# A change to a kernel

A Trainium2 kernel in raw Bass. Each change is traced through the code before it is run; then its result is given, and at the end why.

## The inputs

The reference program's inputs, by name, type and shape:

~~~text
x: float32 [4, 512, 512]
ctx_512: float32 [4, 512, 128]
L0_xattn_q_norm_w: float32 [512]
L0_xattn_k_norm_w: float32 [128]
L0_xattn_w_out: float32 [512, 512]
L0_ffn_W_router: float32 [512, 8]
L0_ffn_W_gate: float32 [512, 1376]
L0_ffn_W_up: float32 [512, 1376]
L0_ffn_W_down: float32 [1376, 512]
L0_ffn_sA_gate: float32 [512, 8]
L0_ffn_sB_gate: float32 [8, 1376]
L0_ffn_sA_up: float32 [512, 8]
L0_ffn_sB_up: float32 [8, 1376]
L0_ffn_sA_down: float32 [1376, 8]
L0_ffn_sB_down: float32 [8, 512]
L0_ffn_A_gate: float32 [8, 512, 8]
L0_ffn_B_gate: float32 [8, 8, 1376]
L0_ffn_A_up: float32 [8, 512, 8]
L0_ffn_B_up: float32 [8, 8, 1376]
L0_ffn_A_down: float32 [8, 1376, 8]
L0_ffn_B_down: float32 [8, 8, 512]
L0_ffn_expert_bias: float32 [8]
L1_xattn_W_k: float32 [128, 128]
L1_xattn_b_k: float32 [128]
L1_xattn_ln_gamma: float32 [512]
L1_xattn_ln_beta: float32 [512]
L1_ffn_router_w: float32 [64, 512]
L1_ffn_w_gate: float32 [64, 512, 192]
L1_ffn_w_up: float32 [64, 512, 192]
L1_ffn_w_down: float32 [64, 192, 512]
~~~

## The kernel

This version passes the check below. Parts that the changes do not touch are left out, as marked.

~~~python
import concourse.bass as bass
from concourse import mybir
F32 = mybir.dt.float32
F32R = mybir.dt.float32r
BF16 = mybir.dt.bfloat16
U32 = mybir.dt.uint32
ALU = mybir.AluOpType
ACT = mybir.ActivationFunctionType
AX = mybir.AxisListType.X
P = 128
B, T, C = 4, 512, 512
NT = T // P
KC = C // P
H, G = 16, 4
HPG = H // G
# ... lines 16 to 21 left out
NF = -(-DFF // P)
# ... lines 23 to 27 left out
E1, K1, F1, CAP = 64, 8, 192, 128
FH = F1 // 2
NTOK = B * T
ROWS = NTOK + P
HROW = C + E1
ABSENT = -3.0e38
EPS_LN, EPS_RMS, EPS_SIM = 1e-5, 1e-5, 1e-6
class Chain:
    def __init__(self, engine, sem, per, base=0):
        self.engine, self.sem, self.per, self.base, self.n = engine, sem, per, base, 0
# ... lines 38 to 47 left out
    def end(self):
        assert self.n == self.per, (self.sem, self.n, self.per)
def build(nc, x, ctx_in, w, out, hx):
# ... lines 51 to 56 left out
        t = nc.alloc_sbuf_tensor_at(name, shape, dt, offset=place["at"])
# ... lines 58 to 62 left out
    PS = nc.alloc_psum_tensor("PS", [P, 8 * 512], F32)
    def bank(i, a=0, b=512, parts=P):
        return PS[0:parts, i * 512 + a:i * 512 + b]
    projected = PS[:, 0:2 * 512].rearrange("p (t c) -> p t c", t=NT)[:, :, 0:PJ]
    ident = sb("ident", [P, P])
    identb = sb("identb", [P, P], BF16)
    mask_qk = sb("mask_qk", [P, P], BF16)
    mask_kq = sb("mask_kq", [P, P], BF16)
    zrow = sb("zrow", [1, 512], BF16)
    dummy = sb("dummy", [P, 1])
    revt = sb("revt", [E1, T])
    KEYS = [sb(f"KEYS{i}", [E1, CAP + T]) for i in range(2)]
# ... lines 75 to 96 left out
    rw = sb("rw", [P, KC, E1])
    X = sb("X", [P, NT, C])
    XIN = sb("XIN", [P, NT, C])
# ... lines 100 to 106 left out
    XN = sb("XN", [P, NT, C])
# ... lines 108 to 118 left out
    HN = sb("HN", [P, NT, HROW])
    KS = sb("KS", [P, NT, P])
    QS = [sb(f"QS{n}", [P, NT, P]) for n in range(HPG)]
    KST = sb("KST", [P, T], F32R)
    QST = [sb(f"QST{n}", [P, T], F32R) for n in range(HPG)]
# ... lines 124 to 157 left out
    XTF = sb("XTF", [P, KC, T])
# ... lines 159 to 161 left out
    MK = sb("MK", [P, NT, E1])
# ... lines 163 to 179 left out
    def cols(g, width, at=0, n=None):
# ... lines 181 to 201 left out
    S = {n: sem(n) for n in names}
# ... lines 203 to 214 left out
    def list_round(dve, n, c):
        step = Chain(dve, S["list_dve"], 6, n * 6)
        for h in range(2):
            src, dst = KEYS[h], KEYS[1 - h]
# ... lines 219 to 224 left out
    MAX_UNITS = [(3, 0, 2, 0, 512), (3, 2, 2, 1024, 512), (2, 0, 2, 0, 512), (2, 2, 2, 1024, 512),
                 (1, 0, 4, 0, 256), (0, 0, 4, 1024, 128)]
    PROB_UNITS = [(0, n, 1) for n in range(HPG)] + [(1, n, 1) for n in range(HPG)] + [(2, 0, 2), (2, 2, 2), (3, 0, 4)]
    FIRST_STACKS = ((0, 4), (1, 6), (2, 7), (3, 4), (4, 6))
    ACT_STACKS, DVE_STACKS = 5 + 3 * (G - 1), 2 * (G - 1)
    MU, PU = len(MAX_UNITS), len(PROB_UNITS)
    with nc.Block() as block:
        @block.sync
        def _(sp):
            def load_batch(b):
# ... lines 235 to 237 left out
                sp.dma_start(XIN[:, :, :], rows(x_rows, NT)).then_inc(S["x_loaded"], 16)
            load_batch(0)
            for dst, src in ((cq, w["cos_q"]), (sq, w["sin_q"]), (ck, w["cos_k"]), (sk, w["sin_k"])):
                sp.dma_start(dst[:, :, :], src).then_inc(tables_loaded, 16)
            for dst, src, n in ((wq_bc, w["wq"], C), (wkn_bc, w["wkn"], CKV)):
                sp.dma_start(dst[:, :], bcast(src, n)).then_inc(tables_loaded, 16)
            for dst, src in CONSTANTS:
                sp.dma_start(dst[(slice(None),) * len(src.shape)], src).then_inc(setup_loaded, 16)
            sp.dma_start(bk_col[:, :], w["bk"].rearrange("(p a) -> p a", a=1)).then_inc(setup_loaded, 16)
            for dst, src, n in ((gam, w["gamma"], T), (bet, w["beta"], T), (ebias, w["ebias"], E0)):
                sp.dma_start(dst[:, :], bcast(src, n)).then_inc(setup_loaded, 16)
            sp.wait_ge(setup_dve, 1)
            sp.dma_start(hx[NTOK:ROWS, :], ZR[:, :]).then_inc(S["hx_stored"], 16)
            sp.dma_start(out[NTOK:ROWS, :], ZR[:, 0:C]).then_inc(S["out_stored"], 16)
            with sp.Fori(0, B) as b:
                sp.wait_ge(S["v_ready"], 1 + G * (b + 1))
                alone(sp, "sp")
                sp.wait_ge(S["x1_ready"], 1 + NT * (b + 1))
# ... lines 256 to 259 left out
                sp.dma_start(revt[:, :], w["revt"][:, bass.ds(b * T, T)]).then_inc(S["rev_loaded"], 16)
                def load_w(f, slot):
# ... lines 262 to 266 left out
                    sp.dma_start(WRAW[slot][:, :], w["ffn"][bass.ds(f * P, P), :]).then_inc(w_loaded[slot], 16)
# ... lines 268 to 271 left out
                sp.wait_ge(S["key_ready"], 1 + b + 1)
                alone(sp, "sp")
                sp.dma_start(rows(hx[bass.ds(b * T, T), :], NT), HN[:, :, :]).then_inc(S["hx_stored"], 16)
                sp.dma_start(rows(out[bass.ds(b * T, T), :], NT), X[:, :, :]).then_inc(S["out_stored"], 16)
            sp.wait_ge(S["hx_stored"], 16 * (B + 1))
            sp.wait_ge(S["out_stored"], 16 * (B + 1))
        @block.gpsimd
        def _(pool):
# ... lines 280 to 284 left out
            def front_power(fb, n):
                pool.wait_ge(S["f_in"], 1 + 2 * fb + n)
# ... lines 287 to 291 left out
            def front_q(fb, t):
                pool.wait_ge(S["qab_ready"], 1 + NT * fb + t + 1)
                if not isinstance(t, int):
                    alone(pool, "pool")
                pool.tensor_tensor(QR[:, row(t), :], QA.unsqueeze(1), QB.unsqueeze(1), ALU.add).then_inc(S["q_ready"], 1)
            gstep = Chain(pool, S["g_pool"], POOL_G)
            def stacks(gi, g):
                gstep.base, gstep.n = gi * POOL_G, 0
                pool.wait_ge(S["stack_T"], 1 + 5 * gi)
                kin = KR[:, :, cols(g, HD)].unsqueeze(2).broadcast_to([P, NT, 2, HD])
# ... lines 302 to 306 left out
                for n in range(HPG):
                    qin = QR[:, :, cols(g, P, n * HD, HD)].unsqueeze(2).broadcast_to([P, NT, 2, HD])
# ... lines 309 to 313 left out
            def values(gi, g):
# ... lines 315 to 317 left out
                pool.tensor_copy(diagonal, CTX[:, :, cols(g, HD)].unsqueeze(2).broadcast_to(
                    [P, NT, HPG, HD])).then_inc(S["v_ready"], 1)
            def first_group(fb):
                pool.wait_ge(S["q_ready"], 1 + NT * (fb + 1))
                pool.wait_ge(S["k_ready"], 1 + fb + 1)
                stacks(fb * G, 0)
                values(fb * G, 0)
# ... lines 325 to 329 left out
            with pool.Fori(0, B) as b:
# ... lines 331 to 351 left out
                def hidden(f, slot):
                    pool.wait_ge(S["hid_ready"], 1 + b * NF + f + 1)
                    pool.wait_ge(S["dn_ps"], 1 + b * NF + f - 1)
                    hid_split(slot)
                def hid_split(slot):
                    alone(pool, "pool")
                    pool.tensor_copy(HH[slot][:, :], HID[:, :]).then_inc(S["hh_ready"], 1)
                def hidden_tail(f, slot):
                    pool.wait_ge(S["hh_ready"], 1 + b * NF + f + 1)
                    pool.tensor_tensor(HL[slot][:, :], HID[:, :], HH[slot][:, :], ALU.subtract).then_inc(S["hl_ready"], 1)
# ... lines 362 to 383 left out
        def _(act):
            act.wait_ge(setup_loaded, SETUP_LOADED)
            for dst, src in ((woH, wo_raw), (acH, ac_raw), (sel, sel_raw)):
                act.activation(dst[:, :, :], src[:, :, :], ACT.Copy).then_inc(setup_act, 1)
            act.activation(bdH[:, :], bd_raw[:, :], ACT.Copy).then_inc(setup_act, 1)
            def first_group(fb):
                act.wait_ge(S["ctxT_ps"], 1 + fb + 1)
                act.activation(XN[:, 3, :], bank(5), ACT.Copy).then_inc(S["ctxT_sb"], 1)
                for item, bk in FIRST_STACKS:
                    if item == 3:
                        act.wait_ge(S["kvT_ps"], 1 + fb + 1)
                        act.activation(KVT[:, :], bank(5), ACT.Identity, bias=bk_col[:, 0:1]).then_inc(S["kv_act"], 1)
                    act.wait_ge(S["stack_T"], 1 + 5 * G * fb + item + 1)
                    act.activation(([KST] + QST)[item][:, :], bank(bk), ACT.Copy).then_inc(S["stack_sb_a"], 1)
                act.wait_ge(S["kv_ps"], 1 + fb + 1)
                act.activation(KV[:, :, :], bank(7).rearrange("p (t d) -> p t d", t=NT),
                               ACT.Copy).then_inc(S["kv_row"], 1)
            first_group(0)
            with act.Fori(0, B) as b:
                def stacks(gi):
                    for item, dst in ((0, KST), (1, QST[0]), (3, QST[2])):
                        act.wait_ge(S["stack_T"], 1 + 5 * gi + item + 1)
                        act.activation(dst[:, :], bank(item), ACT.Copy).then_inc(S["stack_sb_a"], 1)
                def probabilities(gi):
                    for u, (j, n0, nh) in enumerate(PROB_UNITS):
                        act.wait_ge(S["st_ps"], 1 + PU * gi + u + 1)
                        act.activation(PTj(j)[:, n0:n0 + nh, :], bank(4 + u % 2, 0, nh * (NT - j) * P).rearrange(
                            "p (n q) -> p n q", n=nh), ACT.Exp).then_inc(S["pt_ready"], 1)
                def unload(gi):
# ... lines 413 to 415 left out
                    act.activation(SUMS[hi, :], PS[hi, 6 * 512:7 * 512], ACT.Copy).then_inc(S["sums_sb"], 1)
                    act.activation(SUMS[lo, :], PS[lo, 7 * 512:8 * 512], ACT.Copy).then_inc(S["sums_sb"], 1)
                    act.wait_ge(S["o_ready"], 1 + gi)
                    act.activation(UN[lo, :], PS[lo, 6 * 512:7 * 512], ACT.Copy).then_inc(S["out_sb"], 1)
                    act.activation(UN[hi, :], PS[hi, 7 * 512:8 * 512], ACT.Copy).then_inc(S["out_sb"], 1)
                with act.Fori(0, G - 1) as g:
                    probabilities(b * G + g)
                    stacks(b * G + g + 1)
                    unload(b * G + g)
                probabilities(b * G + G - 1)
# ... lines 426 to 432 stand in the diff
                                   ACT.Copy).then_inc(S["xT_hi"], 1)
                act.wait_ge(S["pj_ps"], 1 + 2 * (b + 1))
                act.activation(r8[0][:, :, :], projected[:, :, 0:E0], ACT.Exp, scale=-1.0).then_inc(S["sig_ready"], 1)
                N0, N1 = NF // 2 + 1, NF // 2
                def wg_hi(f, slot, loads):
                    act.wait_ge(w_loaded[slot], 16 * loads)
                    act.activation(WHI[slot][:, 0:WD], WRAW[slot][:, 0:WD], ACT.Copy).then_inc(S["wg_hi"], 1)
                def wd_hi(slot):
                    act.activation(WHI[slot][:, WD:WCOLS], WRAW[slot][:, WD:WCOLS], ACT.Copy).then_inc(S["wd_hi"], 1)
# ... lines 442 to 445 left out
                def chunk(f, slot, next_loads):
                    if next_loads is not None:
                        act.wait_ge(S["up_ps"], 1 + b * NF + f)
                        wg_hi(f + 1, 1 - slot, next_loads)
                    if not (isinstance(f, int) and f < 2):
                        act.wait_ge(S["dn_ps"], 1 + b * NF + f - 1)
                    wd_hi(slot)
                    silu(f)
                wg_hi(0, 0, b * N0 + 1)
                for h in range(2):
                    act.wait_ge(S["lx_ps"], 1 + 2 * b + h + 1)
                    act.activation(LXH[:, h, :], bank(6 + h, parts=LR), ACT.Copy).then_inc(S["lx_hi"], 1)
                act.wait_ge(S["wxT_ps"], 1 + b + 1)
                act.activation(WXT[:, :], bank(3, parts=LR), ACT.Copy).then_inc(S["wxT_sb"], 1)
                chunk(0, 0, b * N1 + 1)
                with act.Fori(0, NF // 2 - 1) as i:
                    for d in (1, 2):
                        chunk(2 * i + d, d % 2, (b * N0 + i + 2) if d == 1 else (b * N1 + i + 2))
                chunk(NF - 2, 1, (b + 1) * N0)
# ... lines 465 to 470 stand in the diff
                                   ACT.Copy).then_inc(S["xT3_sb"], 1)
                act.wait_ge(S["o1_ps"], 1 + b + 1)
                act.activation(OT1[:, :], bank(4), ACT.Copy, scale=float(C) ** -0.5).then_inc(S["o1_sb"], 1)
# ... lines 474 to 478 left out
                for t in range(NT):
                    act.wait_ge(S["xT4_ps"], 1 + NT * b + t + 1)
                    act.activation(XTF[:, :, t * P:(t + 1) * P], bank(4 + t).rearrange("p (k q) -> p k q", k=KC),
                                   ACT.Copy).then_inc(S["xT4_sb"], 1)
# ... lines 483 to 486 left out
        def _(dve):
# ... lines 488 to 490 left out
            def sig(instruction, name, value):
                instruction.then_inc(S[name], 1)
                dve.wait_ge(S[name], 1 + value)
            def front_norms(fb):
                fstep.base, fstep.n = fb * KSTEPS["f_dve"], 0
                dve.wait_ge(S["ctx_loaded"], 16 * (fb + 1))
                dve.wait_ge(S["x_loaded"], 16 * (fb + 1))
                alone(dve, "dve")
                for i in range(2 * NT):
                    ins = dve.bn_stats(FST6[:, i, :], CTX[:, i, :] if i < NT else XIN[:, i - NT, :])
                    if i < 2 * NT - 1:
                        ins.then_inc(S["f_dve"], 1)
                        fstep.n += 1
                    else:
                        fstep(ins)
                for i in range(2 * NT):
                    alone(dve, "dve")
                    ins = dve.bn_aggr(FMV[:, i, :], FST6[:, i, :])
                    if i < 2 * NT - 1:
                        ins.then_inc(S["f_dve"], 1)
                        fstep.n += 1
                    else:
                        fstep(ins)
                fstep(dve.tensor_tensor(fscale[:, :], FMV[:, 0:NT, 0], FMV[:, 0:NT, 0], ALU.mult))
                fstep(dve.tensor_tensor(fscale[:, :], fscale[:, :], FMV[:, 0:NT, 1], ALU.add))
# ... lines 516 to 521 stand in the diff
                sig(dve.tensor_scalar(fvar2[:, :], fscale[:, :], EPS_RMS, None, ALU.add), "f_in", 2 * fb + 2)
                dve.wait_ge(S["f_out"], 1 + 2 * fb + 2)
                fstep(dve.tensor_tensor(fscale[:, :], finv[:, NT:2 * NT], fms[:, :], ALU.mult))
            def rotary(xm, qa, qb, tab_c, tab_s, last):
# ... lines 526 to 528 left out
                last(dve.tensor_tensor(hv(qb, ROT, HD), hv(xm, 0, ROT), hv(tab_s, ROT, HD), ALU.mult))
            def front_q(fb, t):
                if isinstance(t, int):
                    xt, sc, mn, tc, ts = XIN[:, t, :], fscale[:, t:t + 1], FMV[:, NT + t, 0:1], cosw[:, t, :], sinw[:, t, :]
                else:
                    xt, sc, mn = (XIN[:, bass.ds(t, 1), :].rearrange("p t c -> p (t c)"), fscale[:, bass.ds(t, 1)],
                                  FMV[:, bass.ds(NT + t, 1), 0])
                    tc, ts = (tab[:, bass.ds(t, 1), :].rearrange("p t c -> p (t c)") for tab in (cosw, sinw))
                dve.wait_ge(S["q_ready"], 1 + NT * fb + t)
                fstep(dve.tensor_scalar(XW, xt, mn, sc, ALU.subtract, ALU.mult))
                rotary(XW, QA, QB, tc, ts, lambda ins: sig(ins, "qab_ready", NT * fb + t + 1))
            def front_k(fb):
                dve.wait_ge(S["q_ready"], 1 + NT * (fb + 1))
                flat = lambda ap: ap.rearrange("p t c -> p (t c)")
                fstep(dve.tensor_tensor(XW.rearrange("p (t c) -> p t c", t=NT), CTX[:, :, :],
                                        finv[:, 0:NT].unsqueeze(2).broadcast_to([P, NT, CKV]), ALU.mult))
                rotary(XW, QA, QB, flat(cosk[:, :, :]), flat(sink[:, :, :]), fstep)
                sig(dve.tensor_tensor(flat(KR[:, :, :]), QA, QB, ALU.add), "k_ready", fb + 1)
            setup = Chain(dve, setup_dve, None)
            setup(dve.memset(ZR[:, :], 0.0))
            setup(dve.memset(zrow[:, :], 0.0))
            setup(dve.memset(mhalf[:, :], -0.5))
            setup(dve.memset(V8[:, :, :], 0.0))
            for n in range(HPG):
                c0 = n * P + (n * HD + P // 2) % P
                setup(dve.memset(V8[:, :, c0:c0 + HD], 1.0))
# ... lines 555 to 560 stand in the diff
                                                     (cosk, sink, wkn_bc, ck, sk, G)):
                    def heads(ap, a, b):
                        return ap.rearrange("p (h d) -> p h d", h=nh)[:, :, a:b]
                    def table(ap, a, b):
                        return ap[:, t, a:b].unsqueeze(1).broadcast_to([P, nh, b - a])
# ... lines 566 to 580 left out
            with dve.Fori(0, B) as b:
# ... lines 582 to 585 left out
                def stats(tile, make, name):
                    for t in range(NT + 1):
                        if t < NT:
                            make(t)
                        if t > 0:
                            dve.wait_ge(S[name], 1 + NT * b + t)
                            n = step.post(dve.bn_stats(ST6[:, t - 1, :], tile(t - 1)))
                    step.need(n)
                    alone(dve, "dve")
                    for t in range(NT):
                        n = step.post(dve.bn_aggr(MV[:, t, :], ST6[:, t, :]))
                    step.need(n)
# ... lines 598 to 607 stand in the diff
                    dve.wait_ge(S[ready], 1 + NT * (b + 1))
                step(dve.memset(NM2[:, :], 0.0))
                alone(dve, "dve")
                def maxima(gi):
                    for i, (t, n0, nh, at, width) in enumerate(MAX_UNITS):
                        dve.wait_ge(S["s_ps"], 1 + MU * gi + i + 1)
                        src = PS[:, at:at + nh * width].rearrange("p (n k) -> p n k", n=nh)[:, :, 0:(t + 1) * P]
                        dve.tensor_reduce(NM[:, t * HPG + n0:t * HPG + n0 + nh], src, AX, ALU.max,
                                          negate=True).then_inc(S["s_max"], 1)
                    dve.wait_ge(S["s_max"], 1 + MU * (gi + 1))
                    dve.wait_ge(S["mt_ps"], 1 + gi)
                    gstep(dve.tensor_copy(NM2[:, 0:16].bitcast(F32R), NM[:, :]))
                    sig(dve.tensor_tensor(NM2[:, 32:48], NM[:, :], NM2[:, 0:16], ALU.subtract), "nm_ready", gi + 1)
                    dve.wait_ge(S["mt_ps"], 1 + gi + 1)
                    sig(dve.tensor_tensor(RM[:, :].rearrange("p (t q) -> p t q", t=NT),
                                          bank(3, 0, P).unsqueeze(1).broadcast_to([P, NT, P]), blockmask[:, :, :],
                                          ALU.mult), "rm_ready", gi + 1)
                def normalise(gi, g):
# ... lines 626 to 631 left out
                    sig(dve.tensor_copy(RDB[:, :, :], RD[:, :].unsqueeze(2).broadcast_to([P, NT * HPG, HD])),
# ... lines 633 to 637 left out
                    sig(dve.tensor_tensor(OT[:, row(g), :], bank(1).unsqueeze(1), UN[:, :].unsqueeze(1), ALU.mult),
# ... lines 639 to 642 left out
                with dve.Fori(0, G - 1) as g:
# ... lines 644 to 646 left out
                    for i, (item, bk, dst) in enumerate(((2, 2, QST[1]), (4, 5, QST[3]))):
                        dve.wait_ge(S["stack_T"], 1 + 5 * (gi + 1) + item + 1)
                        sig(dve.tensor_copy(dst[:, :], bank(bk)), "stack_sb_d", DVE_STACKS * b + 2 * g + i + 1)
                    maxima(gi + 1)
                    normalise(gi, g)
                gstep.end()
                gstep.base, gstep.n = (b * G + G - 1) * DVE_G + 1, 0
                normalise(b * G + G - 1, G - 1)
# ... lines 655 to 665 stand in the diff
                    sig(dve.tensor_tensor(XTL[:, :, sl], bank(4 + t).rearrange("p (k q) -> p k q", k=KC),
                                          XTH[:, :, sl], ALU.subtract), "xT_lo", NT * b + t + 1)
                n = step.post(dve.memset(WX[:, :, 0:R0], 1.0 / R0))
                dve.wait_ge(S["sig_ready"], 1 + b + 1)
                step(dve.tensor_scalar(r8[1][:, :, :], r8[0][:, :, :], 1.0, None, ALU.add))
                step(dve.reciprocal(r8[0][:, :, :], r8[1][:, :, :]))
                step(dve.tensor_tensor(r8[1][:, :, :], r8[0][:, :, :],
                                       ebias[:, :].unsqueeze(1).broadcast_to([P, NT, E0]), ALU.add))
# ... lines 674 to 684 left out
                step(dve.tensor_reduce(sm[2][:, :], r8[2][:, :, :], AX, ALU.add))
                step(dve.tensor_scalar(sm[3][:, :], sm[2][:, :], 1e-8, float(R0), ALU.add, ALU.mult))
                step(dve.reciprocal(sm[2][:, :], sm[3][:, :]))
                step(dve.tensor_tensor(r8[3][:, :, :], r8[2][:, :, :],
                                       sm[2][:, :].unsqueeze(2).broadcast_to([P, NT, E0]), ALU.mult))
                step(dve.tensor_copy(WX[:, :, R0:LR].rearrange("p t (e r) -> p t e r", e=E0),
                                     r8[3][:, :, :].unsqueeze(3).broadcast_to([P, NT, E0, R0])))
                sig(dve.tensor_tensor(LG[:, :, :, :], projected[:, :, E0:PJ].rearrange("p t (h r) -> p t h r", h=2),
                                      WX[:, :, :].unsqueeze(2).broadcast_to([P, NT, 2, LR]), ALU.mult),
                    "lg_ready", b + 1)
                def w_rest(n, slot, a, z, hi, lo):
# ... lines 696 to 705 stand in the diff
                    sig(dve.tensor_tensor(HID[:, :], SIL[:, :], bank(1), ALU.mult), "hid_ready", b * NF + f + 1)
                w_rest(0, 0, 0, WD, "wg_hi", "wg_lo")
                for h in range(2):
                    dve.wait_ge(S["lx_hi"], 1 + 2 * b + h + 1)
# ... lines 710 to 717 stand in the diff
                    for d in (1, 2):
                        chunk(2 * i + d, d % 2)
                        list_round(dve, (NF // 2 - 1) * 2 * b + 2 * i + d - 1, 2 * i + d - 1)
# ... lines 721 to 723 left out
                chunk(NF - 2, 1)
# ... lines 725 to 727 left out
                chunk(NF - 1, 0, last=True)
                dve.wait_ge(S["ha_ps"], 1 + b + 1)
                dve.wait_ge(S["wxT_sb"], 1 + b + 1)
# ... lines 731 to 740 stand in the diff
                for t in range(NT):
                    scaled[t] = step.post(dve.scalar_tensor_tensor(
                        out=Y[:, t, :], in0=bank(t), scalar=MV[:, t, 0:1], in1=gam[:, :],
                        op0=ALU.subtract, op1=ALU.mult))
                inverse_root()
                for t in range(NT + 1):
                    if t < NT:
                        step.need(scaled[t])
                        shifted[t] = step.post(dve.scalar_tensor_tensor(
                            out=Y[:, t, :], in0=Y[:, t, :], scalar=sm[1][:, t:t + 1], in1=bet[:, :],
                            op0=ALU.mult, op1=ALU.add))
# ... lines 752 to 755 left out
                dve.wait_ge(S["e_ready"], 1 + NT * (b + 1))
                step(dve.reciprocal(sm[2][:, :], ssum[:, :]))
                def x3(t):
# ... lines 759 to 767 stand in the diff
                dve.wait_ge(S["lgt_exp"], 1 + b + 1)
                step(dve.tensor_reduce(sm[2][:, :], SC[:, :, :], AX, ALU.add))
                step(dve.reciprocal(sm[3][:, :], sm[2][:, :]))
                step(dve.tensor_tensor(SC[:, :, :], SC[:, :, :], sm[3][:, :].unsqueeze(2).broadcast_to([P, NT, E1]),
# ... lines 772 to 780 left out
                sig(dve.tensor_scalar(MK[:, :, :], SR[:, :, :], 0.0, None, ALU.is_lt), "mk_ready", b + 1)
                step(dve.tensor_tensor(SR[:, :, :], MK[:, :, :], SC[:, :, :], ALU.mult))
                step(dve.tensor_reduce(sm[2][:, :], SR[:, :, :], AX, ALU.add))
                step(dve.tensor_scalar(sm[3][:, :], sm[2][:, :], 1e-20, None, ALU.add))
                step(dve.reciprocal(sm[2][:, :], sm[3][:, :]))
                step(dve.tensor_tensor(HN[:, :, C:HROW], SR[:, :, :],
# ... lines 787 to 793 stand in the diff
        def _(pe):
            def three(dst, a, b_, first, last, **kw):
                pe.matmul(dst, a[0], b_[0], start=first, stop=False, **kw)
                pe.matmul(dst, a[0], b_[1], start=False, stop=False, **kw)
                return pe.matmul(dst, a[1], b_[0], start=False, stop=last, **kw)
            def stack_T(gi, items):
                for item, bk in items:
                    pe.wait_ge(S["stack_ready"], 1 + 5 * gi + item + 1)
# ... lines 802 to 807 stand in the diff
                    mm = pe.transpose(bank(5, t * P, (t + 1) * P), CTX[:, t, :], ident[:, :])
                mm.then_inc(S["ctxT_ps"], 1)
                if o1_read is not None:
                    pe.wait_ge(S["o1_sb"], o1_read)
                stack_T(fb * G, FIRST_STACKS[0:3])
                pe.wait_ge(S["ctxT_sb"], 1 + fb + 1)
                ctxT = XN[:, 3, :]
                pe.matmul(bank(5), wk[:, :], ctxT, start=True, stop=True).then_inc(S["kvT_ps"], 1)
                for i in (3, 4):
                    pe.wait_ge(S["stack_sb_a"], 1 + ACT_STACKS * fb + i - 2)
                    stack_T(fb * G, FIRST_STACKS[i:i + 1])
                pe.wait_ge(S["stack_sb_a"], 1 + ACT_STACKS * fb + 3)
                pe.wait_ge(S["kv_act"], 1 + fb + 1)
                for t in range(NT):
                    mm = pe.transpose(bank(7, t * P, (t + 1) * P), KVT[:, t * P:(t + 1) * P], ident[:, :])
# ... lines 823 to 846 stand in the diff
                    if "scores" in parts:
                        pe.wait_ge(S["pt_ready"], 1 + PU * gi + max(u - 1, 0))
                        masks((4 + u % 2) * 512, nh, n_q, 0, mask_kq)
                    for n in range(nh):
                        at = (4 + u % 2) * 512 + n * n_q
                        if "scores" in parts:
                            pe.matmul(PS[:, at:at + n_q], KST[:, j * P:(j + 1) * P], QST[n0 + n][:, j * P:T],
                                      start=False, stop=False, skip_group_check=True)
                        if "maxima" in parts:
                            mm = pe.matmul(PS[:, at:at + n_q], sel[:, n0 + n, :], RM[:, j * P:T], start=False,
                                           stop=True, skip_group_check=True)
                    if "maxima" in parts:
                        mm.then_inc(S["st_ps"], 1)
                def times_v(gi, *units):
                    for u in units:
                        j, n0, nh = PROB_UNITS[u]
# ... lines 863 to 868 left out
                        for n in range(n0, n0 + nh):
                            mm = pe.matmul(bank(6 + n // 2, j * P, T), V8[:, j, n * P:(n + 1) * P], PTj(j)[:, n, :],
                                           start=(j == 0 and n % 2 == 0), stop=(j == NT - 1), skip_group_check=True)
                        if u == PU - 1:
                            mm.then_inc(S["pv_ps"], 1)
                def divisors(gi, part):
                    if part == "sums":
                        pe.wait_ge(S["sums_sb"], 1 + 2 * (gi + 1))
                        for t in range(NT):
                            mm = pe.transpose(bank(0, t * P, (t + 1) * P), SUMS[:, t * P:(t + 1) * P], ident[:, :])
                        mm.then_inc(S["sums_T"], 1)
                    else:
                        pe.wait_ge(S["sums_inv"], 1 + gi + 1)
                        for t in range(NT):
                            mm = pe.matmul(bank(1, t * P, (t + 1) * P), RDB[:, t * HPG:(t + 1) * HPG, :].rearrange(
                                "p n d -> p (n d)"), ident[:, :], start=True, stop=True)
# ... lines 885 to 893 left out
                def group(gi, g, following):
# ... lines 895 to 915 left out
                    if following:
                        pe.wait_ge(S["stack_sb_a"], 1 + ACT_STACKS * b + 5 + 3 * (g + 1))
                        pe.wait_ge(S["stack_sb_d"], 1 + DVE_STACKS * b + 2 * (g + 1))
                        max_unit(gi + 1, 0)
                        max_unit(gi + 1, 1)
                        times_v(gi, 5)
                        max_unit(gi + 1, 2)
                        times_v(gi, 6)
                        max_unit(gi + 1, 3)
                        times_v(gi, 7)
                        max_unit(gi + 1, 4)
                        times_v(gi, 8)
                        max_unit(gi + 1, 5)
# ... lines 929 to 932 left out
                    else:
                        times_v(gi, 5, 6, 7, 8, 9, 10)
                        divisors(gi, "sums")
# ... lines 936 to 945 stand in the diff
                alone(pe, "pe")
                with pe.Fori(0, G - 1) as g:
                    group(b * G + g, g, True)
                group(b * G + G - 1, G - 1, False)
                for k0, k1 in ((0, KC - 1), (KC - 1, KC)):
# ... lines 951 to 954 left out
                    else:
                        pe.wait_ge(S["oT_last_lo"], 1 + b + 1)
# ... lines 957 to 964 stand in the diff
                    pe.wait_ge(S["xn_ready"], 1 + NT * b + t + 1)
                    for k in range(KC):
                        mm = pe.transpose(bank(4 + t, k * P, (k + 1) * P), XN[:, t, k * P:(k + 1) * P], ident[:, :])
# ... lines 968 to 976 left out
                def gate_up(f, slot):
                    hi, lo = WHI[slot], WLO[slot]
                    pe.wait_ge(S["wg_lo"], 1 + b * NF + f + 1)
                    for h, (bk, free, done) in enumerate(((0, "sil_ready", "gate_ps"), (1, "hid_ready", "up_ps"))):
                        pe.wait_ge(S[free], 1 + b * NF + f)
                        for k in range(KC):
                            c0 = k * 2 * P + h * P
                            three(bank(bk), (hi[:, c0:c0 + P], lo[:, c0:c0 + P]), (XTH[:, k, :], XTL[:, k, :]),
                                  k == 0, False)
                        c0 = WBG + h * P
                        three(bank(bk), (hi[0:LR, c0:c0 + P], lo[0:LR, c0:c0 + P]), (LXH[:, h, :], LXL[:, h, :]),
                              False, True).then_inc(S[done], 1)
                def down(f, slot):
                    hi, lo = WHI[slot], WLO[slot]
                    pe.wait_ge(S["wd_lo"], 1 + b * NF + f + 1)
                    pe.wait_ge(S["hl_ready"], 1 + b * NF + f + 1)
                    three(bank(2, parts=LR), (hi[:, WAD:WAD + LR], lo[:, WAD:WAD + LR]),
                          (HH[slot][:, :], HL[slot][:, :]), False, False, skip_group_check=True)
                    for t in range(NT):
                        sl = slice(t * P, (t + 1) * P)
                        mm = three(bank(4 + t), (HH[slot][:, sl], HL[slot][:, sl]),
                                   (hi[:, WD:WD + C], lo[:, WD:WD + C]), False, False, skip_group_check=True)
                    mm.then_inc(S["dn_ps"], 1)
                pe.wait_ge(S["lg_ready"], 1 + b + 1)
                for h in range(2):
                    for t in range(NT):
                        mm = pe.transpose(bank(6 + h, t * P, (t + 1) * P, parts=LR), LG[:, t, h, :], ident[:, :])
                    mm.then_inc(S["lx_ps"], 1)
                for t in range(NT):
                    mm = pe.transpose(bank(3, t * P, (t + 1) * P, parts=LR), WX[:, t, :], ident[:, :])
# ... lines 1007 to 1014 stand in the diff
                        gate_up(2 * i + d, d % 2)
                        down(2 * i + d - 1, (d + 1) % 2)
                slot = (NF - 1) % 2
                hi, lo = WHI[slot], WLO[slot]
                pe.wait_ge(S["wd_lo"], 1 + b * NF + NF)
                pe.wait_ge(S["hl_ready"], 1 + b * NF + NF)
                three(bank(2, parts=LR), (hi[:, WAD:WAD + LR], lo[:, WAD:WAD + LR]), (HH[slot][:, :], HL[slot][:, :]),
                      False, True, skip_group_check=True).then_inc(S["ha_ps"], 1)
                for t in range(NT):
                    sl = slice(t * P, (t + 1) * P)
                    mm = three(bank(4 + t), (HH[slot][:, sl], HL[slot][:, sl]),
                               (hi[:, WD:WD + C], lo[:, WD:WD + C]), False, False, skip_group_check=True)
                mm.then_inc(S["dn_ps"], 1)
                pe.wait_ge(S["ld_lo"], 1 + b + 1)
                for t in range(NT):
                    sl = slice(t * P, (t + 1) * P)
                    three(bank(4 + t), (LDH[:, sl], LDL[:, sl]), (bdH[:, :], bdL[:, :]), False, True,
                          skip_group_check=True).then_inc(S["ffn_ps"], 1)
                for t in range(NT):
                    pe.wait_ge(S["xn3_ready"], 1 + NT * b + t + 1)
                    for k in range(KC):
                        mm = pe.transpose(bank(t, k * P, (k + 1) * P), XN[:, t, k * P:(k + 1) * P], ident[:, :])
                    mm.then_inc(S["xT3_ps"], 1)
                pe.wait_ge(S["xT3_sb"], 1 + NT * (b + 1))
                for k in range(KC):
                    mm = pe.matmul(bank(4), KV[:, k, :], XTF[:, k, :], start=(k == 0), stop=(k == KC - 1))
# ... lines 1041 to 1046 left out
                pe.wait_ge(S["stack_sb_a"], 1 + ACT_STACKS * (b + 1) + 5)
                pe.wait_ge(S["kv_act"], 1 + b + 2)
                pe.wait_ge(S["kv_row"], 1 + b + 2)
                for t in range(NT):
                    pe.wait_ge(S["xn4_ready"], 1 + NT * b + t + 1)
                    for k in range(KC):
                        mm = pe.transpose(bank(4 + t, k * P, (k + 1) * P), HN[:, t, k * P:(k + 1) * P], ident[:, :])
                    mm.then_inc(S["xT4_ps"], 1)
# ... lines 1055 to 1069 stand in the diff
    NW = NX = 12
    W1 = [sb(f"W1_{s}", [P, KC, 2 * F1]) for s in range(NW)]
    W2 = [sb(f"W2_{s}", [FH, 2, C]) for s in range(NW)]
# ... lines 1073 to 1093 left out
    with nc.Block() as block:
        @block.sync
        def _(sp):
# ... lines 1097 to 1109 left out
            experts(sp, reload, NW, E1)
        @block.gpsimd
        def _(pool):
# ... lines 1113 to 1120 left out
            def scatter(e, s, first=False):
# ... lines 1122 to 1127 left out
                pool.indirect_dma_start(out=out, out_offset=bass.IndirectOffsetOnAxis(ap=IDX1[s][:, 0:1], axis=0),
                                        in_=YE[s % 4][:, :], in_offset=None, compute_op=ALU.add,
# ... lines 1130 to 1141 left out
            experts(pool, expert, NX - AHEAD, E1 - AHEAD)
            for e in range(E1 - AHEAD, E1):
                scatter(e, e % NX)
            pool.wait_ge(scattered, 16 * E1)
        @block.tensor
        def _(pe):
            def rows_T(e, s, r):
                pe.wait_ge(gathered[s], 16 * (r + 1))
                pe.wait_ge(M["xgt_sb"], 1 + e - 1 if not isinstance(e, int) or e > 1 else 1)
                for k in range(KC):
                    mm = pe.transpose(bank(s % 2, k * P, (k + 1) * P), XG[s][:, k * P:(k + 1) * P], ident[:, :])
# ... lines 1153 to 1163 left out
            def hidden_T(e, s):
                pe.wait_ge(M["hm"], 1 + e + 1)
                pe.wait_ge(M["hmt_sb"], 1 + e)
                for h in range(2):
                    mm = pe.transpose(bank(4 + s % 2, h * P, (h + 1) * P, parts=FH), HM[s % 2][:, h * FH:(h + 1) * FH],
                                      ident[:, :])
# ... lines 1170 to 1177 left out
            pe.transpose(bank(0, 0, E1), LST[:, :], ident[0:E1, 0:E1]).then_inc(lst_ps, 1)
# ... lines 1179 to 1182 left out
            def expert(e, s, r):
                last = isinstance(e, int) and e == E1 - 1
                gate_up(e, s, r, lambda: hidden_T(e - 1, (s - 1) % NW))
                if not last:
                    rows_T(e + 1, (s + 1) % NW, r + (s + 1) // NW)
                down(e - 1, (s - 1) % NW, r if s else r - 1)
            experts(pe, expert, 1, E1)
            hidden_T(E1 - 1, (E1 - 1) % NW)
            down(E1 - 1, (E1 - 1) % NW, (E1 - 1) // NW)
        @block.scalar
        def _(act):
            def rows_T(e, u):
                act.wait_ge(M["xgt_ps"], 1 + e + 1)
                act.wait_ge(M["gu_ps"], 1 + e - 1 if not isinstance(e, int) or e > 1 else 1)
                act.activation(XGT[u][:, :, :], bank(u).rearrange("p (k q) -> p k q", k=KC),
                               ACT.Copy).then_inc(M["xgt_sb"], 1)
# ... lines 1199 to 1202 left out
            def down(e, s):
# ... lines 1204 to 1206 left out
                act.activation(YE[s % 4][:, :], bank(6 + s % 2), ACT.Copy).then_inc(M["y_sb"], 1)
# ... lines 1208 to 1210 left out
            def expert(e, s, r):
                silu(e, s % 2)
                if not (isinstance(e, int) and e == E1 - 1):
# ... lines 1214 to 1217 left out
            experts(act, expert, 5, E1)
            down(E1 - 1, (E1 - 1) % NW)
        @block.vector
        def _(dve):
            dve.tensor_copy(KEYS[0][:, 0:CAP], LST[:, :]).then_inc(lst_ready, 1)
# ... lines 1223 to 1225 left out
            with dve.Fori(0, CAP // 16) as i:
                list_round(dve, done + i, i)
            dve.wait_ge(S["list_dve"], 6 * (done + CAP // 16))
# ... lines 1229 to 1231 left out
            step = Chain(dve, S["list_dve"], 4, 6 * (done + CAP // 16))
            lt = bank(0, 0, E1)
            step(dve.tensor_scalar(lv[:, :], lt, 0.0, None, ALU.is_gt))
            step(dve.tensor_scalar(LT[:, :], lt, -1.0, float(2 * NTOK), ALU.mult, ALU.add))
            step(dve.tensor_scalar(LT[:, :], LT[:, :], dummy[:, 0:1], None, ALU.subtract))
            step(dve.tensor_tensor(LT[:, :], LT[:, :], lv[:, :], ALU.mult))
            dve.tensor_scalar(IDX[:, :], LT[:, :], dummy[:, 0:1], None, ALU.add).then_inc(idx_ready, 1)
# ... lines 1239 to 1247 left out
            def hidden_T(e, u):
                dve.wait_ge(M["hmt_ps"], 1 + e + 1)
                dve.wait_ge(M["y_ps"], 1 + e - 1 if not isinstance(e, int) or e > 1 else 1)
                dve.tensor_copy(HMT[u][:, :, :], bank(4 + u, 0, 2 * P, parts=FH).rearrange(
# ... lines 1252 to 1262 left out
def shape_constants():
# ... lines 1264 to 1273 left out
    c["revt"] = np.tile(2 * NTOK - np.arange(NTOK, dtype=np.float32), (E1, 1))
# ... lines 1275 to 1338 left out
~~~

## The check

Each version is built for the chip and then run in the instruction-level simulator with its race detector on. The run must end, and the outputs must be finite and agree with the reference within bounds. A version can fail by a data race, a semaphore race, a deadlock, NaN or inf, wrong values, a read of memory that it has not written, or a refusal by the build. The simulator fills memory that was never written with NaN and refuses most reads of bytes that still belong to an earlier tile.

## Change 1, to the kernel above

~~~diff
--- before.py
+++ after.py
@@ -426,7 +426,10 @@
                 unload(b * G + G - 1)
                 act.wait_ge(S["o_ready"], 1 + G * (b + 1))
                 act.activation(OTH[:, G - 1, :], OT[:, G - 1, :], ACT.Copy).then_inc(S["oT_last_hi"], 1)
-                act.wait_ge(S["op_ps"], 1 + NT * (b + 1))
+                act.wait_ge(S["out_stored"], 16 * (b + 1))
+                for t in range(NT):
+                    act.wait_ge(S["op_ps"], 1 + NT * b + t + 1)
+                    act.activation(X[:, t, :], bank(2 + t), ACT.Copy).then_inc(S["x1_ready"], 1)
                 for t in range(NT):
                     act.wait_ge(S["xT_ps"], 1 + NT * b + t + 1)
                     act.activation(XTH[:, :, t * P:(t + 1) * P], bank(4 + t).rearrange("p (k q) -> p k q", k=KC),
@@ -465,6 +468,9 @@
                 chunk(NF - 1, 0, None)
                 act.wait_ge(S["ld_ready"], 1 + b + 1)
                 act.activation(LDH[:, :], LD[:, :], ACT.Copy).then_inc(S["ld_hi"], 1)
+                for t in range(NT):
+                    act.wait_ge(S["ffn_ps"], 1 + NT * b + t + 1)
+                    act.activation(X[:, t, :], bank(4 + t), ACT.Copy).then_inc(S["x2_ready"], 1)
                 for t in range(NT):
                     act.wait_ge(S["xT3_ps"], 1 + NT * b + t + 1)
                     act.activation(XTF[:, :, t * P:(t + 1) * P], bank(t).rearrange("p (k q) -> p k q", k=KC),
@@ -516,6 +522,7 @@
                 fstep(dve.tensor_scalar(fvar[:, 0:NT], fscale[:, :], EPS_RMS, None, ALU.add))
                 sig(dve.tensor_scalar(fvar[:, NT:2 * NT], FMV[:, NT:2 * NT, 1], EPS_LN, None, ALU.add),
                     "f_in", 2 * fb + 1)
+            def front_scales(fb):
                 dve.wait_ge(S["f_out"], 1 + 2 * fb + 1)
                 fstep(dve.tensor_tensor(fscale[:, :], finv[:, NT:2 * NT], finv[:, NT:2 * NT], ALU.mult))
                 fstep(dve.tensor_tensor(fscale[:, :], fscale[:, :], FMV[:, NT:2 * NT, 1], ALU.mult))
@@ -555,6 +562,7 @@
             setup(dve.memset(LST[:, :], 0.0))
             setup(dve.memset(KEYS[0][:, CAP:CAP + T], 0.0))
             front_norms(0)
+            front_scales(0)
             dve.wait_ge(tables_loaded, 16 * 6)
             for t in range(NT):
                 for tab_c, tab_s, wt, c_, s_, nh in ((cosw, sinw, wq_bc, cq, sq, H),
@@ -598,10 +606,11 @@
                 def variances(eps):
                     norms[0] += 1
                     sig(dve.tensor_scalar(sm[0][:, :], MV[:, :, 1], eps, None, ALU.add), "norm_in", 4 * b + norms[0])
-                def layer_norm(make, name, dst, ready):
-                    stats(lambda t: X[:, t, :], make, name)
+                def layer_norm(tile, make, made, in_x, dst, ready):
+                    stats(tile, make, made)
                     variances(EPS_LN)
                     inverse_root()
+                    dve.wait_ge(S[in_x], 1 + NT * (b + 1))
                     for t in range(NT):
                         dve.tensor_scalar(dst[:, t, 0:C], X[:, t, :], MV[:, t, 0:1], sm[1][:, t:t + 1],
                                           ALU.subtract, ALU.mult).then_inc(S[ready], 1)
@@ -655,11 +664,7 @@
                 dve.wait_ge(S["oT_last_hi"], 1 + b + 1)
                 sig(dve.tensor_tensor(OTL[:, G - 1, :], OT[:, G - 1, :], OTH[:, G - 1, :], ALU.subtract),
                     "oT_last_lo", b + 1)
-                dve.wait_ge(S["out_stored"], 16 * (b + 1))
-                def x1(t):
-                    dve.wait_ge(S["op_ps"], 1 + NT * b + t + 1)
-                    dve.tensor_tensor(X[:, t, :], bank(2 + t), XIN[:, t, :], ALU.add).then_inc(S["x1_ready"], 1)
-                layer_norm(x1, "x1_ready", XN, "xn_ready")
+                layer_norm(lambda t: bank(2 + t), lambda t: None, "op_ps", "x1_ready", XN, "xn_ready")
                 for t in range(NT):
                     dve.wait_ge(S["xT_hi"], 1 + NT * b + t + 1)
                     sl = slice(t * P, (t + 1) * P)
@@ -696,10 +701,11 @@
                     dve.wait_ge(S[hi], 1 + b * NF + n + 1)
                     sig(dve.tensor_tensor(WLO[slot][:, a:z], WRAW[slot][:, a:z], WHI[slot][:, a:z], ALU.subtract),
                         lo, b * NF + n + 1)
-                def chunk(f, slot, last=False):
+                def chunk(f, slot, last=False, meanwhile=lambda: None):
                     if not last:
                         w_rest(f + 1, 1 - slot, 0, WD, "wg_hi", "wg_lo")
                     w_rest(f, slot, WD, WCOLS, "wd_hi", "wd_lo")
+                    meanwhile()
                     dve.wait_ge(S["sil_ready"], 1 + b * NF + f + 1)
                     dve.wait_ge(S["up_ps"], 1 + b * NF + f + 1)
                     dve.wait_ge(S["hl_ready"], 1 + b * NF + f)
@@ -710,8 +716,8 @@
                     sig(dve.tensor_tensor(LXL[:, h, :], bank(6 + h, parts=LR), LXH[:, h, :], ALU.subtract),
                         "lx_lo", 2 * b + h + 1)
                 step(dve.tensor_copy(KEYS[0][:, 0:CAP], LST[:, :]))
-                chunk(0, 0)
-                front_norms(b + 1)
+                chunk(0, 0, meanwhile=lambda: front_norms(b + 1))
+                front_scales(b + 1)
                 fdone = fstep.n
                 alone(dve, "dve")
                 with dve.Fori(0, NF // 2 - 1) as i:
@@ -731,10 +737,7 @@
                 sig(dve.tensor_tensor(LD[:, :], bank(2, parts=LR), WXT[:, :], ALU.mult), "ld_ready", b + 1)
                 dve.wait_ge(S["ld_hi"], 1 + b + 1)
                 sig(dve.tensor_tensor(LDL[:, :], LD[:, :], LDH[:, :], ALU.subtract), "ld_lo", b + 1)
-                def x2(t):
-                    dve.wait_ge(S["ffn_ps"], 1 + NT * b + t + 1)
-                    dve.tensor_tensor(X[:, t, :], bank(4 + t), X[:, t, :], ALU.add).then_inc(S["x2_ready"], 1)
-                layer_norm(x2, "x2_ready", XN, "xn3_ready")
+                layer_norm(lambda t: bank(4 + t), lambda t: None, "ffn_ps", "x2_ready", XN, "xn3_ready")
                 stats(bank, lambda t: None, "sim_ps")
                 variances(EPS_SIM)
                 scaled, shifted, peaks = [0] * NT, [0] * NT, 0
@@ -759,9 +762,9 @@
                     dve.scalar_tensor_tensor(out=X[:, t, :], in0=Y[:, t, :], scalar=sm[2][:, t:t + 1],
                                              in1=X[:, t, :], op0=ALU.mult, op1=ALU.add).then_inc(S["x3_ready"], 1)
                 dve.wait_ge(S["hx_stored"], 16 * (b + 1))
-                layer_norm(x3, "x3_ready", HN, "xn4_ready")
+                layer_norm(lambda t: X[:, t, :], x3, "x3_ready", "x3_ready", HN, "xn4_ready")
                 dve.wait_ge(S["lgt_ps"], 1 + b + 1)
-                lg = bank(0, 0, NT * E1).rearrange("p (t e) -> p t e", t=NT)
+                lg = bank(4, 0, NT * E1).rearrange("p (t e) -> p t e", t=NT)
                 step(dve.tensor_reduce(sm[2][:, :], lg, AX, ALU.max))
                 sig(dve.tensor_tensor(SC[:, :, :], lg, sm[2][:, :].unsqueeze(2).broadcast_to([P, NT, E1]),
                                       ALU.subtract), "lgt_max", b + 1)
@@ -787,7 +790,7 @@
                                        sm[2][:, :].unsqueeze(2).broadcast_to([P, NT, E1]), ALU.mult))
                 dve.wait_ge(S["rev_loaded"], 16 * (b + 1))
                 dve.wait_ge(S["mk_ps"], 1 + b + 1)
-                sig(dve.tensor_tensor(KEYS[0][:, CAP:CAP + T], bank(1, parts=E1), revt[:, :],
+                sig(dve.tensor_tensor(KEYS[0][:, CAP:CAP + T], bank(5, parts=E1), revt[:, :],
                                       ALU.mult), "key_ready", b + 1)
             step.end()
         @block.tensor
@@ -802,6 +805,23 @@
                     for t in range(NT):
                         mm = pe.transpose(bank(bk, t * P, (t + 1) * P), ([KS] + QS)[item][:, t, :], ident[:, :])
                     mm.then_inc(S["stack_T"], 1)
+            def masks(at, nh, width, c, mask):
+                per = min(nh, 512 // width)
+                for n in range(0, nh, per):
+                    blocks = PS[:, at + n * width:at + (n + per) * width].rearrange("p (n k) -> p n k", n=per)
+                    pe.matmul(blocks[:, :, c:c + P], identb[:, :], mask[:, :].unsqueeze(1).broadcast_to(
+                        [P, per, P]), start=True, stop=False, skip_group_check=True)
+            def max_unit(gi, i):
+                t, n0, nh, at, width = MAX_UNITS[i]
+                n_keys = (t + 1) * P
+                if i >= 2:
+                    pe.wait_ge(S["s_max"], 1 + MU * gi + i - 1)
+                masks(at, nh, width, t * P, mask_qk)
+                for n in range(nh):
+                    a = at + n * width
+                    mm = pe.matmul(PS[:, a:a + n_keys], QST[n0 + n][:, t * P:(t + 1) * P], KST[:, 0:n_keys],
+                                   start=False, stop=True, skip_group_check=True)
+                mm.then_inc(S["s_ps"], 1)
             def first_group(fb, o1_read):
                 pe.wait_ge(S["ctx_loaded"], 16 * (fb + 1))
                 for t in range(NT):
@@ -823,24 +843,12 @@
                 mm.then_inc(S["kv_ps"], 1)
             pe.wait_ge(setup_loaded, SETUP_LOADED)
             first_group(0, None)
+            pe.wait_ge(S["stack_sb_a"], 1 + 5)
+            pe.wait_ge(S["kv_act"], 1 + 1)
+            pe.wait_ge(S["kv_row"], 1 + 1)
+            max_unit(0, 0)
+            max_unit(0, 1)
             with pe.Fori(0, B) as b:
-                def masks(at, nh, width, c, mask):
-                    per = min(nh, 512 // width)
-                    for n in range(0, nh, per):
-                        blocks = PS[:, at + n * width:at + (n + per) * width].rearrange("p (n k) -> p n k", n=per)
-                        pe.matmul(blocks[:, :, c:c + P], identb[:, :], mask[:, :].unsqueeze(1).broadcast_to(
-                            [P, per, P]), start=True, stop=False, skip_group_check=True)
-                def max_unit(gi, i):
-                    t, n0, nh, at, width = MAX_UNITS[i]
-                    n_keys = (t + 1) * P
-                    if i >= 2:
-                        pe.wait_ge(S["s_max"], 1 + MU * gi + i - 1)
-                    masks(at, nh, width, t * P, mask_qk)
-                    for n in range(nh):
-                        a = at + n * width
-                        mm = pe.matmul(PS[:, a:a + n_keys], QST[n0 + n][:, t * P:(t + 1) * P], KST[:, 0:n_keys],
-                                       start=False, stop=True, skip_group_check=True)
-                    mm.then_inc(S["s_ps"], 1)
                 def prob_unit(gi, u, parts="scores maxima"):
                     j, n0, nh = PROB_UNITS[u]
                     n_q = (NT - j) * P
@@ -936,10 +944,7 @@
                 def rows_of_maxima(gi):
                     pe.wait_ge(S["nm_ready"], 1 + gi + 1)
                     pe.transpose(bank(3, 0, P), NM2[:, :], ident[:, :]).then_inc(S["mt_ps"], 1)
-                pe.wait_ge(S["stack_sb_a"], 1 + ACT_STACKS * b + 5)
-                pe.wait_ge(S["kv_act"], 1 + b + 1)
-                pe.wait_ge(S["kv_row"], 1 + b + 1)
-                for i in range(MU):
+                for i in range(2, MU):
                     max_unit(b * G, i)
                 rows_of_maxima(b * G)
                 open_group(b * G)
@@ -957,8 +962,10 @@
                     for t in range(NT):
                         sl = slice(t * P, (t + 1) * P)
                         for k in range(k0, k1):
+                            if k == 0:
+                                pe.matmul(bank(2 + t), ident[:, :], XIN[:, t, :], start=True, stop=False)
                             mm = three(bank(2 + t), (OTH[:, k, sl], OTL[:, k, sl]), (woH[:, k, :], woL[:, k, :]),
-                                       k == 0, k == KC - 1)
+                                       False, k == KC - 1)
                         if k1 == KC:
                             mm.then_inc(S["op_ps"], 1)
                 for t in range(NT):
@@ -1007,8 +1014,10 @@
                 mm.then_inc(S["wxT_ps"], 1)
                 pe.wait_ge(S["lx_lo"], 1 + 2 * (b + 1))
                 gate_up(0, 0)
-                for bk in (2, 4, 5, 6, 7):
-                    pe.matmul(bank(bk), zrow[:, 0:P], zrow[:, :], start=True, stop=False, skip_group_check=True)
+                pe.matmul(bank(2), zrow[:, 0:P], zrow[:, :], start=True, stop=False, skip_group_check=True)
+                pe.wait_ge(S["x1_ready"], 1 + NT * (b + 1))
+                for t in range(NT):
+                    pe.matmul(bank(4 + t), ident[:, :], X[:, t, :], start=True, stop=False, skip_group_check=True)
                 alone(pe, "pe")
                 with pe.Fori(0, NF // 2) as i:
                     for d in (1, 2):
@@ -1055,15 +1064,16 @@
                 for t in range(NT):
                     pe.wait_ge(S["xT4_sb"], 1 + NT * b + t + 1)
                     for k in range(KC):
-                        mm = pe.matmul(bank(0, t * E1, (t + 1) * E1), XTF[:, k, t * P:(t + 1) * P], rw[:, k, :],
+                        mm = pe.matmul(bank(4, t * E1, (t + 1) * E1), XTF[:, k, t * P:(t + 1) * P], rw[:, k, :],
                                        start=(k == 0), stop=(k == KC - 1))
                 mm.then_inc(S["lgt_ps"], 1)
+                max_unit((b + 1) * G, 0)
+                max_unit((b + 1) * G, 1)
                 pe.wait_ge(S["mk_ready"], 1 + b + 1)
                 alone(pe, "pe")
                 for t in range(NT):
-                    mm = pe.transpose(bank(1, t * P, (t + 1) * P, parts=E1), MK[:, t, :], ident[:, :])
+                    mm = pe.transpose(bank(5, t * P, (t + 1) * P, parts=E1), MK[:, t, :], ident[:, :])
                 mm.then_inc(S["mk_ps"], 1)
-                pe.wait_ge(S["key_ready"], 1 + b + 1)
     place["at"] = part3_base
     LT = sb("LT", [P, E1])
     lv = sb("lv", [P, E1])
~~~

### Trace

1. The diff, in order.
- ACT: the `op_ps` wait becomes an `out_stored` wait plus four copies of banks 2-5 into X, incrementing `x1_ready`.
- ACT: four copies of banks 4-7 into X after `ffn_ps`, incrementing `x2_ready`.
- DVE: `front_norms` is split, with the rest in `front_scales`; setup calls both.
- DVE: `layer_norm` gets its tile and an `in_x` wait. x1 and x2 become PSUM statistics.
- DVE: `front_norms(b + 1)` moves inside `chunk(0, 0)`.
- DVE: `lg` reads bank 4 and the keys read bank 5.
- PE: `masks` and `max_unit` are hoisted; units 0 and 1 run one batch ahead.
- PE: XIN and X enter PSUM through `ident`; the zero matmuls of banks 4-7 go.
- PE: `lgt` goes to bank 4 and `mk` to bank 5; the final `key_ready` wait goes.

2. XIN through PE. `pe.matmul(bank(2 + t), ident[:, :], XIN[:, t, :], start=True, stop=False)` has F32 [128,128] and [128,512] operands and a one-bank output. Every following `three` has first=False, so the bank holds XIN plus the projection. Did PE order itself behind the XIN load? Before `front_q`, DVE waited `x_loaded`. Through `qab_ready`, `q_ready`, the stacks and `stack_ready`, PE follows it. Is XIN reloaded too early? SP waits `x1_ready >= 1 + NT * (b + 1)`, and ACT increments it only after `op_ps`, so all four XIN reads are over.

3. ACT writing X for x1. At b=0 `out_stored >= 16` is met by the ZR store; at b=3 it needs 64, the ZR store plus three batches. Those SP stores depend on the previous batch's `key_ready`, never on this ACT copy, so there is no cycle. Previous DVE reads of X precede `key_ready`, hence the store and this wait. Copies for t=0..3 wait `op_ps` 1+4b+1..1+4b+4, the values PE posts.

4. Statistics. `stats` waits S["op_ps"] at 1+4b+t before `bn_stats` of `bank(2 + t - 1)`, so each bank is complete. F32 PSUM input is legal for DVE, and the passing `stats(bank, ..., "sim_ps")` has the same 512-column form. The normalisation reads X only after `dve.wait_ge(S[in_x], 1 + NT * (b + 1))`. `step.post` still returns n for each tile, so its counts do not move.

5. Can ACT and DVE read one bank at once? ACT's copy of `bank(2 + t)` and DVE's `bn_stats` of it wait on the same `op_ps` value and nothing orders the two. The same holds for banks 4-7 on `ffn_ps`. The Trainium skill's PSUM page says two different engines reading one bank and quadrant together raise PSUM_COLLISION on the chip, reads against reads included. That is a real hazard on silicon. As memory accesses they are two reads, with no byte dependence. Whether the race detector counts read against read is not fixed by any printed line. The printed passing code offers no clear unordered ACT/DVE pair to compare: `projected`, `xT_hi` and `lx_hi` pairs are all chained. This stays open as the main risk.

6. X through PE into banks 4-7. PE waits `x1_ready`, then writes X with start=True; `down` accumulates with start False over t=0..3, and the last `three` stops. Earlier readers of banks 6 and 7 are closed by `lx_lo`; DVE's `xT_lo` reads of 4-7 come before `lx_lo` in DVE order. Bank 2 is still zeroed, and its DVE statistics precede `xn_ready`. The sum is X + FFN, so the ACT copy is the x2 value. ACT overwrites X only after `ffn_ps`, which follows PE's X reads in PE order; DVE's x1 reads precede `xn_ready` and thus the same signal.

7. Reuse of banks 4-7 after x2. PE reaches bank 4 for o1 after `xT3_sb`, posted by ACT after all four x2 copies, and after `xn3_ready`, posted by DVE after its statistics. `x3` reads X after the `x2_ready` wait on the same DVE stream.

8. `front_norms` inside chunk 0. Could DVE wait on pool work that itself waits for `hid_ready`? The moved part waits for the loads, its own signals and `f_in`; the wait for pool's `f_out` is in `front_scales`, after the chunk. That closes the pool cycle. The loads are issued by SP; `load_batch(b + 1)` has its exact place in omitted lines, but the printed waits before them need `v_ready` and `x1_ready`, both already passed. `fdone` is taken after both parts, so the `f_dve` total is unchanged.

9. Early maxima. Unit 0 uses banks 0-1 and unit 1 banks 2-3. At loop end, previous DVE readers of banks 0-3 are the similarity statistics and `scaled`; they precede `x3` and `xn4_ready`, which PE waited for. KST and QST of group (b+1)*G are covered by `stack_sb_a >= 1 + ACT_STACKS*(b+1) + 5`. Before the loop the three waits have the b=0 values 6, 2, 2. `s_ps` order is units 0,1 early then 2..5: for gi=0 DVE sees 2,3 and then 4..7; for gi=4 counts begin at 1+24+1. After b=3 two extra units leave `s_ps` two higher, with no printed waiter; they read `first_group(4)`'s tiles, already produced in the passing loop.

10. Banks 4 and 5 at the tail. `lgt` for t=0 waits `xT4_sb` of t=0, so ACT's read of bank 4 is over. `mk` writes bank 5 after all four `xT4_sb` waits. With `key_ready` gone, may PE overwrite bank 5 before DVE reads the mask? Next, `max_unit(b * G, 2)` waits `s_max >= 1 + MU*gi + 1`. DVE posts that reduction only after its `sig(..., "key_ready")` wait, so bank 5 is read first. Bank 4's DVE readers precede `mk_ready`. After the last batch a Block boundary stands before part 3.

11. Weighing. No deadlock, count error or wrong sum was found. The riskiest new access is the paired ACT/DVE reading of one bank in step 5; data order there is closed by `op_ps`/`ffn_ps` for the reads and by `xn_ready`/`xn3_ready` for reuse, while only a read-against-read bank check would object. The forecast is a pass, with a bank conflict as the chief alternative.

Verdict before the run: it passes the check (chance of passing: 66 in 100).

### Result

The version failed with a data race.

~~~text
PsumBankConflict: PSUM bank conflict (core 0): Activation READ(PS) and the earlier DVE READ(PS) both use PSUM bank 2, partitions 0-31, and nothing orders them: the earlier instruction is DVE instruction #143 and engine Activation is only synchronized with DVE instructions through #142.
Prior Instruction I-1589 : DVE BNStats wait:S[op_ps]>=R[DVE_tmp_1421] out=[dt.float32@ST6_86_set:[[24, 128], [1, 6]]] in=[dt.float32@PS_set+1024:[[4096, 128], [1, 512]]]  update:S[dve_step]++1
Current Instruction I-982 : ACT Activation wait:S[op_ps]>=R[Activation_tmp_979] out=[dt.float32@X_80_set:[[2048, 128], [1, 512]]] in=[dt.float32@PS_set+1024:[[4096, 128], [1, 512]], 0, 1, 0] func=ActivationFunctionType.Copy  update:S[x1_ready]++1
~~~

## Trying a fix

Step 5 found this: `bn_stats` (I-1589, DVE instruction #143) and the `Copy` that posts `x1_ready` (I-982) both read PSUM bank 2 after `op_ps`; Activation is synchronized with DVE only through #142. The `ffn_ps` call repeats the slip. DVE must wait for each copy's own post.

~~~diff
--- before.py
+++ after.py
@@ -665,5 +665,5 @@
                 sig(dve.tensor_tensor(OTL[:, G - 1, :], OT[:, G - 1, :], OTH[:, G - 1, :], ALU.subtract),
                     "oT_last_lo", b + 1)
-                layer_norm(lambda t: bank(2 + t), lambda t: None, "op_ps", "x1_ready", XN, "xn_ready")
+                layer_norm(lambda t: bank(2 + t), lambda t: None, "x1_ready", "x1_ready", XN, "xn_ready")
                 for t in range(NT):
                     dve.wait_ge(S["xT_hi"], 1 + NT * b + t + 1)
@@ -738,5 +738,5 @@
                 dve.wait_ge(S["ld_hi"], 1 + b + 1)
                 sig(dve.tensor_tensor(LDL[:, :], LD[:, :], LDH[:, :], ALU.subtract), "ld_lo", b + 1)
-                layer_norm(lambda t: bank(4 + t), lambda t: None, "ffn_ps", "x2_ready", XN, "xn3_ready")
+                layer_norm(lambda t: bank(4 + t), lambda t: None, "x2_ready", "x2_ready", XN, "xn3_ready")
                 stats(bank, lambda t: None, "sim_ps")
                 variances(EPS_SIM)
~~~

Each `bn_stats` now waits for the copy of its own bank, posted at the same count `1 + NT * b + t`, and that copy follows the PE signal. The statistics still read PSUM and no post is added. ACT waits on no result of these statistics before its copies, so no cycle appears. What remains is a fault hidden behind the first, in the early maxima, the moved banks 4 and 5, or left-out lines; a pass is the likelier outcome. Chance of passing: 75 in 100.

The patched version passed the check.

The run confirms that waiting for `x1_ready` and `x2_ready` before each `bn_stats` cures the conflict; the patched version was not run on a chip. ACT's copies and the statistics from PSUM stay. What is given up is the overlap of the copy and `bn_stats` on one bank; other banks may still overlap. The wait on `S[in_x]` is now redundant in these calls. No run tested the `x2_ready` line alone.

## Why change 1 failed

The deciding rule is in the message and on the Trainium skill's PSUM page: two different engines may not use one bank and quadrant unordered, reads against reads included. A shared wait on PE's count releases both readers and orders neither behind the other. Before the change DVE alone read the sums that `op_ps` and `ffn_ps` announce, in `x1` and `x2`, and its statistics then read X in SBUF.

A run on the chip could go wrong too: where the two reads overlap, that page reports `PSUM_COLLISION`, status 1004 and mostly wrong data.

The trace in hindsight. Step 5 found the exact pair and cited the rule that covers reads. It then left the pair open as the main risk, because "they are two reads, with no byte dependence" and no printed line says whether the race detector counts such reads, and the forecast was still a pass. With the skill page's rule, the unordered pair was ground enough to forecast a failure.

Step 5 also noted that the printed neighbours are chained: for XTL, DVE waits `xT_hi` before reading `bank(4 + t)`, and for LXL it waits `lx_hi`. Those waits are needed for the data in any case, since the subtractions read `XTH` and `LXH`, which ACT's copies write, so these pairs were no evidence either way. Step 11 then ranked a pass above a pair that is unordered in every batch. Step 4 closed the statistics on bank completeness and operand legality, which do not address a second reader. The second site named in step 5, on `ffn_ps`, is ordered in the patched version as well.

To carry over. When a change lets a second engine access a PSUM bank in the same 32-partition quadrant, check for an order between the two accesses themselves. A shared wait on the producer gives none, and two reads conflict just as a read and a write do.
